# A change to a kernel

A Trainium2 kernel in raw Bass. Each change is traced through the code before it is run; then its result is given, and at the end why.

## The inputs

From the reference program:

~~~python
kernel_name = 'mk_seq_preln_d2_jaxref_r8_a732f0'
~~~

The reference program's inputs, by name, type and shape:

~~~text
L0_attn_resid_pre: float32 [2, 512, 256]
L0_attn_W_Q: float32 [16, 256, 128]
L0_attn_W_K: float32 [16, 256, 128]
L0_attn_W_V: float32 [16, 256, 128]
L0_attn_W_O: float32 [16, 128, 256]
L0_attn_b_Q: float32 [16, 128]
L0_attn_b_K: float32 [16, 128]
L0_attn_b_V: float32 [16, 128]
L0_attn_b_O: float32 [256]
L0_ffn_gate_weight: float32 [16, 256]
L0_ffn_expert_bias: float32 [16]
L0_ffn_gate_proj: float32 [16, 128, 256]
L0_ffn_up_proj: float32 [16, 128, 256]
L0_ffn_down_proj: float32 [16, 256, 128]
L0_ffn_shared_gate: float32 [128, 256]
L0_ffn_shared_up: float32 [128, 256]
L0_ffn_shared_down: float32 [256, 128]
L1_attn_q_w: float32 [256, 256]
L1_attn_k_w: float32 [256, 256]
L1_attn_v_w: float32 [256, 256]
L1_attn_q_b: float32 [256]
L1_attn_k_b: float32 [256]
L1_attn_v_b: float32 [256]
L1_attn_out_w: float32 [256, 256]
L1_attn_out_b: float32 [256]
L1_ffn_gate_w: float32 [16, 256]
L1_ffn_expert_bias: float32 [16]
L1_ffn_w_gate: float32 [16, 128, 256]
L1_ffn_w_up: float32 [16, 128, 256]
L1_ffn_w_down: float32 [16, 256, 128]
L1_ffn_sw_gate: float32 [128, 256]
L1_ffn_sw_up: float32 [128, 256]
L1_ffn_sw_down: float32 [256, 128]
~~~

## The kernel

This version passes the check below. Parts that the changes do not touch are left out, as marked.

~~~python
from contextlib import ExitStack
import numpy as np
import concourse.bass as bass
from concourse import mybir
ALU = mybir.AluOpType
ACT = mybir.ActivationFunctionType
AX = mybir.AxisListType
F32 = mybir.dt.float32
F32R = mybir.dt.float32r
BF16 = mybir.dt.bfloat16
P = 128
B, S, D = 2, 512, 256
T = B * S
NT = T // P
QT = S // P
DC = D // P
BANK = 512
LN_EPS = 1e-5
H0, DH0 = 16, 128
N0 = B * H0
SCALE0 = float(1.0 / np.sqrt(DH0))
E, I = 16, 128
# ... lines 23 to 28 left out
H1, DH1 = 16, 16
# ... lines 30 to 32 left out
STK = 64
ROWS_S = 3 * DH1
ROWS_M = ROWS_S + 2
PARTS = ((0, 0), (1, 0), (0, 1))
def fp(ap):
    return ap.bitcast(F32)
def build_program(nc, a, out):
    es = ExitStack()
    with es:
        sems = {}
        def sem(name):
            if name not in sems:
                sems[name] = es.enter_context(nc.semaphore(name))
            return sems[name]
        cursor = [(nc.sbuf_base + 31) // 32 * 32]
        def sb(name, shape, dt=F32):
            t = nc.alloc_sbuf_tensor_at(name, shape, dt, offset=cursor[0])
            size = int(np.prod(shape[1:])) * (2 if dt == BF16 else 4)
            cursor[0] += (size + 31) // 32 * 32
            return t
        x = sb("x", [P, NT, D])
        ident = sb("ident", [P, P])
        xn = sb("xn", [P, NT, D])
# ... lines 56 to 58 left out
        aT = sb("aT", [P, DC, T])
# ... lines 60 to 66 left out
        lower4 = sb("lower4", [P, GROUPS * GROUPS])
        ew_raw = sb("ew_raw", [P, 2, 3 * D])
        region = cursor[0]
# ... lines 70 to 76 stand in the diff
        wv = [sb(f"wv_{p}", [P, DC, DH0], F32R) for p in ("hi", "lo")]
        wo_raw = sb("wo_raw", [P, D])
        wo = [sb(f"wo_{p}", [P, D], F32R) for p in ("hi", "lo")]
        q_in = sb("q_in", [P, 2, S])
        q_sw = sb("q_sw", [P, 2, S])
        q_cos = sb("q_cos", [P, 2, S])
        q_sin = sb("q_sin", [P, 2, S])
        q_rot = sb("q_rot", [P, 2, 2, S])
# ... lines 85 to 91 left out
        den = sb("den", [P, QT])
        dene = sb("dene", [P, QT])
# ... lines 94 to 100 stand in the diff
        score = sb("score", [P, NT, E])
        biased = sb("biased", [P, NT, E])
# ... lines 103 to 120 left out
        ew = [sb(f"ew_{p}", [P, 2, 3 * D], F32R) for p in ("hi", "lo")]
# ... lines 122 to 129 left out
        w1_raw = sb("w1_raw", [P, 6, DC, D])
        w1 = [sb(f"w1_{p}", [P, 5, DC, D], F32R) for p in ("hi", "lo")]
# ... lines 132 to 134 left out
        bv1 = sb("bv1", [P, D])
        bo_b = sb("bo_b", [P, D])
        vx = sb("vx", [P, NT, H1, 2 * DH1])
        zst = sb("zst", [P, 2, S])
        znT = sb("znT", [P, QT, 2, 4 * DH1])
        zc = sb("zc", [P, B * DC, S])
# ... lines 141 to 148 left out
        rc, rs, rr = (sb(f"{name}", [P, 2, S]) for name in ("rc", "rs", "rr"))
        qk1 = [sb(f"qk1_{p}", [P, 2, DC, T], F32R) for p in ("hi", "lo")]
# ... lines 151 to 157 stand in the diff
        def wait(eng, name, value):
            if not known(value) or value > 0:
                eng.wait_ge(sem(name), value)
        def valid(n, count):
            return not known(n) or 0 <= n < count
        def ln_stats(dve, k, h):
            tiles = range(h * QT, (h + 1) * QT)
            for t in tiles:
                if k == 0:
                    dve.wait_ge(sem(f"x_ld{h}"), 16)
                else:
                    dve.wait_ge(sem("x_add"), 4 * (k - 1) + t // 2 + 1)
# ... lines 170 to 174 left out
            dve.tensor_scalar(vareps[:, tiles.start:tiles.stop], meanvar[:, tiles.start:tiles.stop, 1], LN_EPS, None,
                              ALU.add).then_inc(sem("ln_var"), 1)
        def ln_xn(dve, k, h):
            dve.wait_ge(sem("ln_rstd"), 2 * k + h + 1)
            for t in range(h * QT, (h + 1) * QT):
                dve.tensor_scalar(xn[:, t, :], x[:, t, :], meanvar[:, t, 0:1], rstd[:, t:t + 1],
                                  ALU.subtract, ALU.mult).then_inc(sem("xn"), 1)
        def ln_low(dve, k, h):
            for c in range(DC):
                g = DC * h + c
                dve.wait_ge(sem("xT_hi"), 2 * DC * k + g + 1)
                dve.tensor_tensor(xT_lo[:, c, h * S:(h + 1) * S], ps[:, 4 + g, :],
                                  fp(xT_hi[:, c, h * S:(h + 1) * S]), ALU.subtract).then_inc(sem("xT_lo"), 1)
# ... lines 188 to 202 left out
        def ln_pe(pe, k, halves=(0, 1)):
            if k == 0:
                pe.wait_ge(sem("ident"), 16)
            for h in halves:
                for c in range(DC):
                    pe.wait_ge(sem("xn"), k * NT + QT * (h + 1))
# ... lines 209 to 217 left out
        def back_pe(pe, name, count, banks, tiles):
            for i, bank in enumerate(banks):
                wait(pe, name, count)
                for t2 in range(2):
                    t = tiles[2 * i + t2]
                    for c in range(DC):
                        last = pe.transpose(ps[:, bank, t2 * D + c * P:t2 * D + (c + 1) * P],
                                            aT[:, c, t * P:(t + 1) * P], ident[:, :])
                last.then_inc(sem("back"), 1)
        def back_dve(dve, done, banks, tiles):
            for i, bank in enumerate(banks):
                dve.wait_ge(sem("back"), done + i + 1)
                t = tiles[2 * i]
                dve.tensor_tensor(x[:, t:t + 2, :], x[:, t:t + 2, :],
                                  ps[:, bank, :].rearrange("p (t d) -> p t d", t=2), ALU.add).then_inc(sem("x_add"), 1)
# ... lines 233 to 237 left out
        def of_tile(n, qi):
            return QT * (n - 1) + QORDER.index(qi) + 1
        def of_pair(n, t):
            return 2 * (n - 1) + t + 1
        def of_group(n, g):
            return len(TGROUP) * (n - 1) + g + 1
        def a0_pe(pe, i):
            if valid(i + 2, N0):
                n = i + 2
                b = n // H0 if known(n) else batch[0]
                wait(pe, "wqk_lo", n + 1)
                wait(pe, "wT_ev", 3 * (n - 2))
                for t in range(2):
                    for j in range(3 * DC):
                        c, (pw, px) = j // 3, PARTS[j % 3]
                        last = pe.matmul(ps[:, 5 + t, :], wqk[pw][:, t, c, :], (xT_hi, xT_lo)[px][:, c, b * S:(b + 1) * S],
                                         start=j == 0, stop=j == 3 * DC - 1)
                    last.then_inc(sem("q_ps"), 1)
            if valid(i + 1, N0):
                n = i + 1
                wait(pe, "q_rot", 2 * n + 2)
                wait(pe, "v_ev", n)
                wait(pe, "v0", n)
                for qi in QORDER:
                    wait(pe, "sgn", of_tile(n, qi))
                    bank, col = SPOT[qi]
                    pe.matmul(ps[:, bank, col:col + P * (qi + 1)], q_rot[:, par(1), 0, qi * P:(qi + 1) * P],
# ... lines 265 to 276 stand in the diff
                wait(pe, "w", QT * n + QT)
# ... lines 278 to 284 stand in the diff
                            kc = (QT - 1 - qi + j) * P
                            last = pe.transpose(ps[:, bank, col + (qi - j) * P:col + (qi - j + 1) * P],
                                                w[:, qi, kc:kc + P], ident[:, :])
                    last.then_inc(sem("wT_ps"), 1)
            if valid(i + 1, N0):
                n = i + 1
                b = n // H0 if known(n) else batch[0]
                wait(pe, "wv_lo", n + 1)
                wait(pe, "sgn", of_tile(n + 1, 3))
                for j in range(3 * DC):
                    c, (pw, px) = j // 3, PARTS[j % 3]
                    last = pe.matmul(ps[:, 2, :], wv[pw][:, c, :], (xT_hi, xT_lo)[px][:, c, b * S:(b + 1) * S],
                                     start=j == 0, stop=j == 3 * DC - 1)
                last.then_inc(sem("v_ps"), 1)
            if valid(i, N0):
# ... lines 300 to 302 left out
                for j in range(QT):
                    last = pe.matmul(ps[:, 7, j * P:S], v0[:, j * P:(j + 1) * P], wT[:, j, j * P:S],
                                     start=j == 0, stop=j == QT - 1, skip_group_check=True)
                last.then_inc(sem("pv"), 1)
            if valid(i + 1, N0):
# ... lines 308 to 312 left out
        def a0_act(act, i):
            if valid(i + 2, N0):
# ... lines 315 to 321 stand in the diff
            if valid(i + 3, N0):
                n = i + 3
# ... lines 324 to 326 left out
            if valid(i + 1, N0):
                n = i + 1
                for qi in QORDER:
# ... lines 330 to 334 left out
                    src = ps[:, bank, col:col + P * (qi + 1)]
                    act.activation(sabs[:, qi, ROW[qi]], src, ACT.Abs, scale=SCALE0).then_inc(sem("sabs"), 1)
                    wait(act, "w", of_tile(n - 1, qi))
                    act.activation(sgn[:, par(1), qi, ROW[qi]], src, ACT.Sign).then_inc(sem("sgn"), 1)
            if valid(i, N0):
# ... lines 340 to 347 left out
            if valid(i, N0):
# ... lines 349 to 351 left out
                act.activation(wo[0][:, :], wo_raw[:, :], ACT.Copy).then_inc(sem("wo_hi"), 1)
            if valid(i + 1, N0):
# ... lines 354 to 356 left out
                act.activation(vT[:, :], ps[:, 2, :], ACT.Identity,
                               bias=bqkv0[:, 2, bass.ds(n, 1)]).then_inc(sem("v_ev"), 1)
            if valid(i + 1, N0):
                n = i + 1
                for qi in QORDER:
                    wait(act, "nmax", of_tile(n + 1, qi))
                    wait(act, "w", of_tile(n, qi))
                    act.activation(ex[:, qi, ROW[qi]], sabs[:, qi, ROW[qi]], ACT.Exp,
                                   bias=nmax[:, qi:qi + 1]).then_inc(sem("ex"), 1)
            if valid(i, N0):
# ... lines 367 to 369 left out
                act.activation(z0[0][:, :], ps[:, 7, :], ACT.Copy).then_inc(sem("z_hi"), 1)
            if valid(i + 1, N0):
# ... lines 372 to 375 left out
            if valid(i + 2, N0):
                n = i + 2
                wait(act, "wv_ld", 16 * (n + 1))
# ... lines 379 to 406 stand in the diff
                dve.tensor_tensor(z0[1][:, :], ps[:, 7, :], fp(z0[0][:, :]), ALU.subtract).then_inc(sem("z_lo"), 1)
            if valid(i + 1, N0):
                n = i + 1
                wait(dve, "causal", 2 * n + 2)
                for qi in QORDER:
                    wait(dve, "ex", of_tile(n + 1, qi))
                    dve.scalar_tensor_tensor(out=ex[:, qi, ROW[qi]], in0=sgn[:, par(1), qi, ROW[qi]], scalar=0.0,
                                             in1=ex[:, qi, ROW[qi]], op0=ALU.not_equal, op1=ALU.mult,
                                             accum_out=den[:, qi:qi + 1]).then_inc(sem("den"), 1)
                wait(dve, "den", 4 * n + 4)
                dve.tensor_scalar(dene[:, :], den[:, :], 1e-6, None, ALU.add).then_inc(sem("dene"), 1)
                wait(dve, "dene", n + 1)
                dve.reciprocal(rden[:, :], dene[:, :]).then_inc(sem("rden"), 1)
            if valid(i + 1, N0):
# ... lines 421 to 423 left out
                for qi in QORDER:
                    dve.scalar_tensor_tensor(out=w[:, qi, ROW[qi]], in0=ex[:, qi, ROW[qi]], scalar=rden[:, qi:qi + 1],
                                             in1=sgn[:, par(1), qi, ROW[qi]], op0=ALU.mult, op1=ALU.mult).then_inc(sem("w"), 1)
        def a0_pool(pool, i):
            if valid(i + 3, N0):
                n = i + 3
# ... lines 430 to 435 stand in the diff
                pool.sem_inc(sem("signed"), 1)
                for t in (sabs, sgn[:, par(1)]):
                    diag = t[:, :, S - P:S]
                    pool.affine_select(out=diag, in_=diag, compare_op=ALU.is_ge, fill=0.0, base=0,
                                       pattern=[[0, QT], [-1, P]], channel_multiplier=1).then_inc(sem("causal"), 1)
# ... lines 441 to 449 stand in the diff
                pool.tensor_tensor(wo[1][:, :], wo_raw[:, :], fp(wo[0][:, :]), ALU.subtract).then_inc(sem("wo_lo"), 1)
            if valid(i + 2, N0):
                n = i + 2
                wait(pool, "wv_hi", n + 1)
                pool.tensor_tensor(wv[1][:, :, :], wv_raw[:, :, :], fp(wv[0][:, :, :]),
                                   ALU.subtract).then_inc(sem("wv_lo"), 1)
        def a0_sp(sp, i):
            def head(n):
                return n % H0 if known(n) else n - batch[0] * H0
            if valid(i + 2, N0):
                n = i + 2
                for t in range(2):
# ... lines 462 to 485 stand in the diff
            while i <= N0:
                if i in LOOPS0:
                    last, batch[0] = LOOPS0[i]
                    with eng.Fori(i // 2, last // 2) as r:
                        for k in range(2):
                            odd[0] = 1 - k
                            step(eng, 2 * r + 1 + k)
                    i = last + 1
# ... lines 494 to 535 stand in the diff
        GATE_UP = slice(0, 2 * D)
        DOWN = slice(2 * D, 3 * D)
        PER_LAYER = {"gw_ld": 16, "ebias_ld": 32, "ew_ld_0": 16 * (M + 1) // 2, "ew_ld_1": 16 * (M // 2),
                     "cwb_0": 16 * (E // 2), "cwb_1": 16 * (E // 2 - 1), "cwb_first": 2, "cwb_first_ps": 2, "cw_st": 32, "cwT": 2, "logits": 2, "scoreT": 2, "cwT_ps": NT, "gu": 2 * E, "gu_ps": 4 * M}
        ONCE = ("gw_hi", "gw_lo", "score_ps", "cw")
        TWICE = ("guw", "hid_hi", "hid_lo", "y", "silu")
        def wait_f(eng, f, name, value):
            if not known(value) or value > 0:
                eng.wait_ge(sem(name), value + f * PER_LAYER.get(name, 1 if name in ONCE else 2 * M if name in TWICE else M))
        def ffn_steps(eng, step):
            for m in range(2 * PAIR_LOOP[0]):
                step(m, m // 2, m % 2)
            with eng.Fori(*PAIR_LOOP) as r:
                for p in range(2):
                    step(2 * r + p, r, p)
            for m in range(2 * PAIR_LOOP[1], M + 1):
# ... lines 552 to 556 left out
        def ffn_sp(sp, f):
            sp.dma_start(gw_raw[:, :, :], a[f"gw{f}"]).then_inc(sem("gw_ld"), 16)
            sp.dma_start(ebias[:, :], a[f"ebias{f}"].partition_broadcast(P)).then_inc(sem("ebias_ld"), 16)
            sp.dma_start(lower4[:, :], a["lower4"].partition_broadcast(P)).then_inc(sem("ebias_ld"), 16)
            for m in range(2):
                sp.dma_start(ew_raw[:, m, :], a[f"ew{f}"][m]).then_inc(sem(f"ew_ld_{m}"), 16)
        def ffn_sp_run(sp, f):
            def load(m, p):
                src = a[f"ew{f}"][m + 2]
                wait_f(sp, f, "down_lo", m + 1)
                sp.dma_start(ew_raw[:, p, :], src).then_inc(sem(f"ew_ld_{p}"), 16)
# ... lines 568 to 572 left out
            def step(m, k, p):
                if not known(m) or 0 < m < M - 1:
                    src = cw_dram[f][bass.ds(m, 1), :].rearrange("e t -> (e t)").partition_broadcast(P)
                    wait_f(sp, f, "guw", 2 * m)
# ... lines 577 to 582 stand in the diff
                pe.wait_ge(sem("xT_lo"), DC * (2 * (2 * f + 1) + h + 1))
                for j in range(3 * DC):
                    c, (pw, px) = j // 3, PARTS[j % 3]
                    last = pe.matmul(ps[0:E, 2 + h, :], gw[pw][:, c, :], half_of((xT_hi, xT_lo)[px][:, c, :], h),
# ... lines 587 to 593 left out
            def weights():
                wait_f(pe, f, "cw", 1)
                for t in range(NT):
                    last = pe.transpose(ps[:, 2 + t // QT, t % QT * P:(t % QT + 1) * P],
                                        cw[:, t, 0:1].broadcast_to([P, P]), ident[:, :])
# ... lines 599 to 605 left out
            def gate_up(m, p, h):
                if known(m) and (m, h) == (2, 1):
# ... lines 608 to 610 left out
                if known(m) and m == 1:
# ... lines 612 to 614 left out
                for u in range(2):
                    for j in range(3 * DC):
                        c, (pw, px) = j // 3, PARTS[j % 3]
                        col = (u * DC + c) * P
                        last = pe.matmul(ps[:, 4 + 2 * h + u, :], ew[pw][:, p, col:col + P],
                                         half_of((xT_hi, xT_lo)[px][:, c, :], h), start=j == 0, stop=j == 3 * DC - 1)
                    last.then_inc(sem("gu_ps"), 1)
            def down(m, p, h):
# ... lines 623 to 625 left out
                first, end = known(m) and m == 0, known(m) and m == M - 1
                for c in range(DC):
                    for j, (pw, px) in enumerate(PARTS):
                        col = DOWN.start + c * P
                        last = pe.matmul(ps[:, 2 * h + c, :], ew[pw][:, p, col:col + P], hid[px][:, h, :],
                                         start=first and j == 0, stop=end and j == 2, skip_group_check=True)
                last.then_inc(sem("y"), 1)
            def step(m, k, p):
                for h in range(2):
                    if not known(m) or m < M and (m, h) != (2, 0):
                        gate_up(m, p, h)
                    if known(m) and m == 0 and h == 0:
                        logits(1)
                        scores()
                    if known(m) and m == 1 and h == 1:
                        gate_up(2, 0, 0)
                        weights()
                    if not known(m) or m > 0:
                        down(m - 1, 1 - p, h)
            ln_pe(pe, 2 * f + 1, (0,))
            wait_f(pe, f, "gw_lo", 1)
            logits(0)
# ... lines 648 to 654 stand in the diff
                act.activation(half_of(cwT, h), ps[0:E, 2 + h, :], ACT.Sigmoid).then_inc(sem("scoreT"), 1)
            def gate(m, h):
                wait_f(act, f, "gu_ps", 4 * m + 2 * h + 1)
                if known(m) and m == 1:
# ... lines 659 to 666 left out
            def step(m, k, p):
                runs = not known(m) or m < M
                if runs:
                    gate(m, 0)
                if not known(m) or m > 0:
                    hidden(m - 1, 1)
                if runs:
                    gate(m, 1)
                    if known(m) and m == 1:
# ... lines 676 to 680 left out
            for h in range(2):
                wait_f(act, f, "y", of_half(M, h))
                for c in range(DC):
                    act.activation(half_of(aT[:, c, :], h), ps[:, 2 * h + c, :], ACT.Copy).then_inc(sem("aT"), 1)
        def ffn_pool(pool, f):
# ... lines 686 to 689 left out
            def weighted(m, k, p, h):
# ... lines 691 to 696 left out
                pool.tensor_tensor(guw[:, h, :], gu[:, h, :], half_of(cwb[:, p, :], h),
                                   ALU.mult).then_inc(sem("guw"), 1)
# ... lines 699 to 711 left out
            def begin():
                wait_f(pool, f, "gw_hi", 1)
                pool.tensor_tensor(gw[1][:, :, :], gw_raw[:, :, :], fp(gw[0][:, :, :]), ALU.subtract).then_inc(sem("gw_lo"), 1)
# ... lines 715 to 722 left out
        def ffn_dve(dve, f):
# ... lines 724 to 730 left out
            def gated(m, h):
                wait_f(dve, f, "silu", of_half(m + 1, h))
                wait_f(dve, f, "gu_ps", 4 * m + 2 * h + 2)
                if known(m) and m == 0:
                    dve.tensor_tensor(guw[:, h, :], silu[:, h, :], ps[:, 5 + 2 * h, :], ALU.mult).then_inc(sem("guw"), 1)
                else:
                    if not known(m) or m > 1:
                        wait_f(dve, f, "guw", of_half(m, h))
                    dve.tensor_tensor(gu[:, h, :], silu[:, h, :], ps[:, 5 + 2 * h, :], ALU.mult).then_inc(sem("gu"), 1)
            def hidden(m, h):
                wait_f(dve, f, "hid_hi", of_half(m + 1, h))
                dve.tensor_tensor(hid[1][:, h, :], guw[:, h, :], fp(hid[0][:, h, :]), ALU.subtract).then_inc(sem("hid_lo"), 1)
            def step(m, k, p):
                runs, split = not known(m) or m < M, not known(m) or m + 1 < M
                if runs:
                    gated(m, 0)
                if not known(m) or m > 0:
# ... lines 748 to 750 left out
                if known(m) and m < 2:
                    next(route)
                if runs:
                    gated(m, 1)
                    high(m, k, p, "down", DOWN)
                    if known(m) and m == 1:
                        next(route)
                    hidden(m, 0)
                if known(m) and m == 0:
# ... lines 760 to 763 left out
                high(0, 0, 0, "gate", GATE_UP)
            route = ffn_route(dve, f)
# ... lines 766 to 772 stand in the diff
            ln_stats(dve, 2 * f + 1, 1)
            ln_low(dve, 2 * f + 1, 0)
            ln_xn(dve, 2 * f + 1, 1)
            ln_low(dve, 2 * f + 1, 1)
            ffn_steps(dve, step)
# ... lines 778 to 784 stand in the diff
                ins.then_inc(sem(f"route{f}"), 1)
                done[0] += 1
            def prev():
                dve.wait_ge(sem(f"route{f}"), done[0])
            def ranked(count, n, value, gt, eq, lower, rank):
                of_j = value.unsqueeze(2).broadcast_to([P, count, n, n])
                of_i = value.unsqueeze(3).broadcast_to([P, count, n, n])
# ... lines 792 to 795 left out
                then(dve.tensor_tensor(eq, eq, lower.unsqueeze(1).broadcast_to([P, count, n * n]), ALU.mult))
                prev()
                then(dve.tensor_tensor(gt, gt, eq, ALU.add))
                prev()
                then(dve.tensor_reduce(rank.rearrange("p (t i) -> p t i", i=n), sq[0], AX.X, ALU.add))
# ... lines 801 to 805 left out
            then(dve.tensor_tensor(biased[:, :, :], score[:, :, :], ebias[:, :].unsqueeze(1).broadcast_to([P, NT, E]), ALU.add))
# ... lines 807 to 856 left out
            dve.scalar_tensor_tensor(out=cw[:, :, :], in0=chosen[:, :, :], scalar=ROUTE_SCALE[f],
                                     in1=wrec[:, :].unsqueeze(2).broadcast_to([P, NT, E]),
                                     op0=ALU.mult, op1=ALU.mult).then_inc(sem("cw"), 1)
# ... lines 860 to 894 left out
        def turn_order():
# ... lines 896 to 912 left out
            return order + [("y", 2 * QT - 1), ("zT", QUADS - 1), ("zc", B * DC - 1)]
        TURNS = turn_order()
        def turn_bank(kind, n):
            return 8 - TURN_BANKS + TURNS.index((kind, n)) % TURN_BANKS
        def turn_wait(eng, kind, n):
            k = TURNS.index((kind, n)) - TURN_BANKS
# ... lines 919 to 921 left out
            if kind == "y":
                eng.wait_ge(sem("y_add"), n + 1)
            else:
                eng.wait_ge(sem({"max": "max", "taken": "nmT", "zT": "znT", "zc": "zc", "qk": "rs", "v": "v1"}[kind]), n + 1)
        def a1_sp(sp):
            sp.wait_ge(sem("x_add"), 4)
            sp.wait_ge(sem("ones_st"), 16 * 8)
            for part in range(6):
                sp.dma_start(w1_raw[:, part, :, :], a["w1"][:, part]).then_inc(sem(f"w1_ld{part // 2}"), 16)
            for dst, name in ((cos1, "cos1"), (sin1, "sin1")):
# ... lines 932 to 939 stand in the diff
                for part in range(2):
                    if part == 0:
# ... lines 942 to 946 left out
                    for j in range(3):
                        if PARTS[j][t] == part:
                            sp.dma_start(rows[:, j * DH1:(j + 1) * DH1, :],
                                         fp(qk1[part][:, t, mt, h * S:(h + 1) * S])).then_inc(sem("stk_st"), 16)
            def load(n):
                for t, dst in enumerate((qs, ks)):
                    sp.dma_start(fp(dst[:, n % SLOTS, :]), stk_dram[t][n * P:(n + 1) * P, :]).then_inc(sem(f"stage_ld{n % SLOTS}"), 16)
            def maxima(quad):
                sp.wait_ge(sem("nmT"), quad + 1)
                for pair in range(2):
                    for part in range(2):
                        sp.dma_start(fp(qs[ROWS_S + part:P:STK, (2 * quad + pair) % SLOTS, :]),
                                     fp(nmT[part * 16 + pair * 8:part * 16 + pair * 8 + 8, quad % 2, :])
# ... lines 960 to 973 left out
            for quad in range(QUADS):
# ... lines 975 to 983 left out
                if quad == 1:
                    stack(7)
                    sp.wait_ge(sem("stk_st"), 16 * 3 * 8)
                    sp.wait_ge(sem("x_add"), 8)
                    ffn_sp(sp, 1)
        def a1_pe(pe):
# ... lines 990 to 1009 left out
            def maximum(n):
                quad, j, qi = tile_at(n)
                slot, rows = head_rows(quad, j, ROWS_S)
# ... lines 1013 to 1051 left out
            def scores(n):
                s, j = divmod(n, HEADS)
                quad, kt = divmod(s, QT)
                slot_at, rows = head_rows(quad, j, ROWS_M)
# ... lines 1056 to 1060 left out
            def pv(s, j):
# ... lines 1062 to 1069 left out
                pe.matmul(ps[2 * DH1 * j:2 * DH1 * (j + 1), PV_BANK, :], vx[:, t, hd, :], e1[:, s % 2 * HEADS + j, :],
                          start=kt == 0, stop=kt == QT - 1, skip_group_check=True).then_inc(sem("pv1"), 1)
# ... lines 1072 to 1113 left out
            pe.wait_ge(sem("zc"), B * DC)
# ... lines 1115 to 1168 left out
        def a1_pool(pool):
# ... lines 1170 to 1176 left out
            for g in range(len(GROUPS1)):
# ... lines 1178 to 1183 left out
                pool.tensor_tensor(rr[:, g % 2, :], rc[:, g % 2, :], rs[:, g % 2, :], ALU.add).then_inc(sem("rr"), 1)
                if g >= LOW_DVE:
                    low(g)
            pool.wait_ge(sem("bo_ld"), 16)
            pool.wait_ge(sem("xn"), 3 * NT)
            for h in range(B):
                pool.tensor_tensor(x[:, h * QT:(h + 1) * QT, :], x[:, h * QT:(h + 1) * QT, :],
                                   bo_b[:, :].unsqueeze(1).broadcast_to([P, QT, D]), ALU.add).then_inc(sem("x_bo"), 1)
        def a1_dve(dve):
# ... lines 1193 to 1198 left out
            def group_half(g, sw, bank):
                t, mt, h = GROUPS1[g]
                dst, table = ((rc, cos1), (rs, sin1))[sw]
                dve.wait_ge(sem("qk1_ps"), 2 * g + sw + 1)
                wait(dve, "rr", g - 1)
                dve.scalar_tensor_tensor(out=dst[:, g % 2, :], in0=ps[:, bank, :],
                                         scalar=b1[:, 2 * t + sw, mt:mt + 1], in1=table[:, :],
                                         op0=ALU.add, op1=ALU.mult).then_inc(sem("rs"), 1)
            def v_pair(v, bank):
                dve.wait_ge(sem("v1_ps"), v + 1)
                dve.tensor_tensor(vx[:, 2 * v:2 * v + 2, :, 0:DH1],
                                  ps[:, bank, :].rearrange("p (t h d) -> p t h d", t=2, h=H1),
                                  bv1[:, :].rearrange("p (h d) -> p h d", h=H1).unsqueeze(1).broadcast_to([P, 2, H1, DH1]),
                                  ALU.add).then_inc(sem("v1"), 1)
# ... lines 1213 to 1225 left out
            def normal(quad):
# ... lines 1227 to 1231 left out
                dve.tensor_tensor(znT[:, :, quad % 2, :].rearrange("p i (j d) -> p i j d", j=HEADS), zt[:, :, :, 0:DH1],
                                  rd[:, :, :].unsqueeze(3).broadcast_to([P, QT, HEADS, DH1]), ALU.mult).then_inc(sem("znT"), 1)
# ... lines 1234 to 1243 left out
            def y_add(t, bank):
                dve.wait_ge(sem("y1"), t + 1)
                dve.tensor_tensor(x[:, t, :], x[:, t, :], ps[:, bank, 0:D], ALU.add).then_inc(sem("y_add"), 1)
                if t % 2 == 1:
                    dve.wait_ge(sem("y_add"), t + 1)
                    dve.sem_inc(sem("x_add"), 1)
# ... lines 1250 to 1260 left out
            for s in range(STEPS):
                for j in range(HEADS):
                    slot(s, j)
                if TAIL_Y <= s < TAIL_Y + QT:
                    t = s - TAIL_Y
                    if t == 0:
                        dve.wait_ge(sem("x_bo"), B)
# ... lines 1268 to 1270 left out
        def a1_end_dve(dve):
            for t in range(QT):
                dve.wait_ge(sem("y1"), QT + t + 1)
                dve.tensor_tensor(x[:, QT + t, :], x[:, QT + t, :], ps[:, tail_bank(t), 0:D], ALU.add).then_inc(sem("y_add"), 1)
                if t % 2 == 1:
                    dve.wait_ge(sem("y_add"), QT + t + 1)
                    dve.sem_inc(sem("x_add"), 1)
        block = es.enter_context(nc.Block())
        @block.sync
        def _(sp):
            def x_load(h):
                sp.dma_start(x[:, h * QT:(h + 1) * QT, :], a["x"].rearrange("(t p) d -> p t d", p=P)[:, h * QT:(h + 1) * QT, :]
                             ).then_inc(sem(f"x_ld{h}"), 16)
            x_load(0)
# ... lines 1285 to 1295 stand in the diff
            for h in range(2):
                sp.wait_ge(sem("x_add"), 4 * 4 - 2 + 2 * h)
                sp.dma_start(out.rearrange("(t p) d -> p t d", p=P)[:, h * QT:(h + 1) * QT, :],
                             x[:, h * QT:(h + 1) * QT, :]).then_inc(sem("out"), 16)
            sp.wait_ge(sem("out"), 32)
# ... lines 1301 to 1309 stand in the diff
            ffn_pe(pe, 1)
# ... lines 1311 to 1318 stand in the diff
            a1_act(act)
            ln_act(act, 3)
# ... lines 1321 to 1331 stand in the diff
            ffn_dve(dve, 1)
# ... lines 1333 to 1340 stand in the diff
            ffn_pool(pool, 1)
def _rope_tables():
# ... lines 1343 to 1345 left out
    cos0, sin0 = np.repeat(np.cos(f0), 2, 0), np.repeat(np.sin(f0), 2, 0)
    sin0[0::2] *= -1.0
# ... lines 1348 to 1351 left out
    return cos0, sin0, cos1, sin1
def _layout(i):
# ... lines 1354 to 1356 left out
    d = {"x": i["L0_attn_resid_pre"].reshape(T, D), "ident": np.eye(P, dtype=np.float32)}
    d["cos0"], d["sin0"], d["cos1"], d["sin1"] = _rope_tables()
    def heads(wt):
        return wt.reshape(H0, DC, P, DH0).transpose(0, 2, 1, 3)
    d["wqk0"] = np.stack([heads(i["L0_attn_W_Q"]), heads(i["L0_attn_W_K"])], axis=2)
    d["wv0"] = heads(i["L0_attn_W_V"])
    d["wo0"] = i["L0_attn_W_O"].reshape(H0, DH0, D)
    bias = np.stack([i["L0_attn_b_Q"], i["L0_attn_b_K"], i["L0_attn_b_V"]])
    d["bqkv0"] = np.tile(bias.transpose(2, 0, 1), (1, 1, B))
    d["bo0"] = i["L0_attn_b_O"].reshape(DC, P).T
# ... lines 1367 to 1377 left out
    swap = (np.arange(D) // DH1) * DH1 + (np.arange(D) + DH1 // 2) % DH1
# ... lines 1379 to 1395 left out
~~~

## The check

Each version is built for the chip and then run in the instruction-level simulator with its race detector on. The run must end, and the outputs must be finite and agree with the reference within bounds. A version can fail by a data race, a semaphore race, a deadlock, NaN or inf, wrong values, a read of memory that it has not written, or a refusal by the build. The simulator fills memory that was never written with NaN and refuses most reads of bytes that still belong to an earlier tile. The race detector takes semaphore waits and drains, with what follows from them, as order. Queue order serves between TensorE's matmuls and transposes, except in the row-tile case below; on another engine it does not order a compute instruction's write after an earlier compute instruction's read, whatever the distance. It also counts as data races, when nothing orders them, two engines on one PSUM bank and 32-partition quadrant, reads included; two matmuls from different row tiles of one tiling mode into one bank and quadrant; and two Pool instructions in which different Q7 cores both read or both write the same 16 partitions, the cores being counted from each operand's start partition. A wait on an engine's compute instruction covers its earlier compute instructions. Most reads of SBUF or PSUM bytes last written under another tensor's name are refused, padding included.

## Change 1, to the kernel above

~~~diff
--- before.py
+++ after.py
@@ -70,7 +70,7 @@
         cos0 = sb("cos0", [P, S])
         sin0 = sb("sin0", [P, S])
         bqkv0 = sb("bqkv0", [P, 3, N0])
-        bo0 = sb("bo0", [P, DC])
+        bo0_b = sb("bo0_b", [P, D])
         wqk_raw = sb("wqk_raw", [P, 2, DC, DH0])
         wqk = [sb(f"wqk_{p}", [P, 2, DC, DH0], F32R) for p in ("hi", "lo")]
         wv_raw = sb("wv_raw", [P, DC, DH0])
@@ -94,7 +94,6 @@
         rden = sb("rden", [P, QT])
         wT = sb("wT", [P, QT, S])
         z0 = [sb(f"z0_{p}", [P, S], F32R) for p in ("hi", "lo")]
-        zero_r = sb("zero_r", [P, S], F32R)
         ones_r = sb("ones_r", [P, S], F32R)
         l0_end = cursor[0]
         gw = [sb(f"gw_{p}", [P, DC, E], F32R) for p in ("hi", "lo")]
@@ -151,7 +150,7 @@
         assert cursor[0] <= nc.sbuf_usable_end
         ps = es.enter_context(nc.psum_tensor("ps", [P, 8, BANK], F32))
         cw_dram = [nc.dram_tensor(f"cw_dram{k}", (E, T), F32).ap() for k in range(2)]
-        bo_dram = nc.dram_tensor("bo_dram", (D,), F32).ap()
+        bo_dram = [nc.dram_tensor(f"bo_dram{k}", (D,), F32).ap() for k in range(2)]
         stk_dram = [nc.dram_tensor(f"stk_{t}", (N1 * P, S), F32).ap() for t in ("q", "k")]
         def known(v):
             return isinstance(v, int)
@@ -265,12 +264,15 @@
                               q_rot[:, par(1), 1, 0:P * (qi + 1)], start=True, stop=True).then_inc(sem("s"), 1)
             if valid(i - 1, N0):
                 n = i - 1
+                first = known(n) and n % H0 == 0
                 wait(pe, "z_lo", n + 1)
                 wait(pe, "wo_lo", n + 1)
-                for c in range(DC):
+                if first and n > 0:
+                    wait(pe, "x_add", 2)
+                for t in range(QT):
                     for j, (pw, pz) in enumerate(PARTS):
-                        last = pe.matmul(ps[:, c, :], wo[pw][:, c * P:(c + 1) * P], z0[pz][:, :],
-                                         start=False, stop=j == 2, skip_group_check=True)
+                        last = pe.matmul(ps[:, t // 2, t % 2 * D:(t % 2 + 1) * D], z0[pz][:, t * P:(t + 1) * P], wo[pw][:, :],
+                                         start=first and t % 2 == 0 and j == 0, stop=j == 2, skip_group_check=True)
                 last.then_inc(sem("o"), 1)
             if valid(i, N0):
                 n = i
@@ -278,7 +280,7 @@
                 wait(pe, "z_lo", n)
                 for g, js in enumerate(TGROUP):
                     if g:
-                        wait(pe, "q_ev", of_pair(min(n + 3, N0) if known(n) else n + 3, g - 1))
+                        wait(pe, "q_cos", of_pair(min(n + 3, N0) if known(n) else n + 3, g - 1))
                     for j in js:
                         bank, col = TSPOT[j]
                         for qi in range(j, QT):
@@ -315,7 +317,6 @@
                 n = i + 2
                 for t in range(2):
                     wait(act, "q_ps", of_pair(n + 1, t))
-                    wait(act, "q_cos", of_pair(n, t))
                     wait(act, "q_sin", of_pair(n, t))
                     act.activation(q_in[:, t, :], ps[:, 5 + t, :], ACT.Identity,
                                    bias=bqkv0[:, t, bass.ds(n, 1)]).then_inc(sem("q_ev"), 1)
@@ -379,28 +380,19 @@
                 wait(act, "v_ps", n)
                 act.activation(wv[0][:, :, :], wv_raw[:, :, :], ACT.Copy).then_inc(sem("wv_hi"), 1)
         def a0_dve(dve, i):
-            def rotated(t):
-                n = i + 2
-                wait(dve, "q_cos", of_pair(n + 1, t))
-                wait(dve, "q_sin", of_pair(n + 1, t))
-                wait(dve, "s", QT * (n - 1))
-                dve.tensor_tensor(q_rot[:, par(2), t, :], q_cos[:, t, :], q_sin[:, t, :], ALU.add).then_inc(sem("q_rot"), 1)
             if valid(i + 2, N0):
                 n = i + 2
                 for t in range(2):
                     wait(dve, "q_ev", of_pair(n + 1, t))
                     wait(dve, "q_rot", of_pair(n, t))
-                    dve.tensor_tensor(q_cos[:, t, :], q_in[:, t, :], cos0[:, :], ALU.mult).then_inc(sem("q_cos"), 1)
+                    dve.scalar_tensor_tensor(out=q_cos[:, t, :], in0=ps[:, 5 + t, :], scalar=bqkv0[:, t, bass.ds(n, 1)],
+                                             in1=cos0[:, :], op0=ALU.add, op1=ALU.mult).then_inc(sem("q_cos"), 1)
             if valid(i + 1, N0):
                 n = i + 1
                 wait(dve, "causal", 2 * n + 1)
                 for qi in QORDER:
                     dve.tensor_reduce(nmax[:, qi:qi + 1], sabs[:, qi, ROW[qi]], AX.X, ALU.max,
                                       negate=True).then_inc(sem("nmax"), 1)
-            if valid(i + 2, N0):
-                rotated(0)
-            if valid(i + 2, N0):
-                rotated(1)
             if valid(i, N0):
                 n = i
                 wait(dve, "z_hi", n + 1)
@@ -430,6 +422,12 @@
                 wait(pool, "wqk_hi", n + 1)
                 pool.tensor_tensor(wqk[1][:, :, :, :], wqk_raw[:, :, :, :], fp(wqk[0][:, :, :, :]),
                                    ALU.subtract).then_inc(sem("wqk_lo"), 1)
+            if valid(i + 2, N0):
+                n = i + 2
+                for t in range(2):
+                    wait(pool, f"swap{t}", 32 * (n + 1))
+                    wait(pool, "q_rot", of_pair(n, t))
+                    pool.tensor_tensor(q_sin[:, t, :], q_sw[:, t, :], sin0[:, :], ALU.mult).then_inc(sem("q_sin"), 1)
             if valid(i + 1, N0):
                 n = i + 1
                 wait(pool, "sgn", QT * n + QT)
@@ -441,9 +439,10 @@
             if valid(i + 2, N0):
                 n = i + 2
                 for t in range(2):
-                    wait(pool, f"swap{t}", 32 * (n + 1))
-                    wait(pool, "q_rot", of_pair(n, t))
-                    pool.tensor_tensor(q_sin[:, t, :], q_sw[:, t, :], sin0[:, :], ALU.mult).then_inc(sem("q_sin"), 1)
+                    wait(pool, "q_cos", of_pair(n + 1, t))
+                    wait(pool, "q_sin", of_pair(n + 1, t))
+                    wait(pool, "s", QT * (n - 1))
+                    pool.tensor_tensor(q_rot[:, par(2), t, :], q_cos[:, t, :], q_sin[:, t, :], ALU.add).then_inc(sem("q_rot"), 1)
             if valid(i, N0):
                 n = i
                 wait(pool, "wo_hi", n + 1)
@@ -462,24 +461,24 @@
                     wait(sp, "q_ev", of_pair(n + 1, t))
                     for o in range(2):
                         sp.dma_start(q_sw[o:P:2, t, :], q_in[1 - o:P:2, t, :]).then_inc(sem(f"swap{t}"), 16)
-            if valid(i + 1, N0):
-                n = i + 1
+            if valid(i, N0):
+                n = i
                 src = a["wo0"][head(n)]
                 wait(sp, "wo_lo", n)
                 sp.dma_start(wo_raw[:, :], src).then_inc(sem("wo_ld"), 16)
+            if valid(i + 2, N0):
+                n = i + 2
+                src = a["wv0"][head(n)]
+                wait(sp, "wv_lo", n)
+                sp.dma_start(wv_raw[:, :, :], src).then_inc(sem("wv_ld"), 16)
             if valid(i + 4, N0):
                 n = i + 4
                 src = a["wqk0"][head(n)]
                 wait(sp, "wqk_lo", n)
                 sp.dma_start(wqk_raw[:, :, :, :], src).then_inc(sem("wqk_ld"), 16)
-            if valid(i + 3, N0):
-                n = i + 3
-                src = a["wv0"][head(n)]
-                wait(sp, "wv_lo", n)
-                sp.dma_start(wv_raw[:, :, :], src).then_inc(sem("wv_ld"), 16)
         batch = [0]
         odd = [0]
-        LOOPS0 = {1: (H0 - 6, 0), H0 + 1: (N0 - 6, 1)}
+        LOOPS0 = {3: (H0 - 6, 0), H0 + 3: (N0 - 6, 1)}
         def par(ahead):
             return (odd[0] + ahead) % 2
         def a0_steps(eng, step, at=None, i=-4):
@@ -494,42 +493,44 @@
                 else:
                     odd[0] = i % 2
                     step(eng, i)
-                    if at and i in (H0, N0):
-                        at(eng, i // H0 - 1)
+                    if at:
+                        at(eng, i)
                     i += 1
-        def a0_between_sp(sp, b):
-            if b > 0:
+        def a0_at_sp(sp, i):
+            if i == 2:
+                for k in range(2):
+                    sp.dma_start(bo_dram[k].rearrange("(c p) -> c p", p=P), a[f"bo{k}"].rearrange("p c -> c p"),
+                                 allow_slow_non_contiguous=True).then_inc(sem("bo_st"), 16)
+            if i == H0 - 4:
+                sp.wait_ge(sem("bo_st"), 32)
+                sp.dma_start(bo0_b[:, :], bo_dram[0].partition_broadcast(P)).then_inc(sem("bo0_ld"), 16)
+            if i == H0:
+                ffn_sp(sp, 0)
+        def ones_sp(sp, t, g):
+            rows = stk_dram[t].rearrange("(b h r) s -> b h r s", b=B, r=STK)
+            sp.wait_ge(sem("ones"), 1)
+            for h in range(B):
+                sp.dma_start(rows[h, g * H1 // 2:(g + 1) * H1 // 2, ROWS_S:STK, :],
+                             fp(ones_r[:, :])).then_inc(sem("ones_st"), 16)
+        def a0_at_pool(pool, i):
+            if i == H0 - 2:
+                pool.wait_ge(sem("bo0_ld"), 16)
+                pool.wait_ge(sem("xn"), NT)
+            if i in (H0 - 2, H0 - 1):
+                h = i - (H0 - 2)
+                pool.tensor_tensor(x[:, h * QT:(h + 1) * QT, :], x[:, h * QT:(h + 1) * QT, :],
+                                   bo0_b[:, :].unsqueeze(1).broadcast_to([P, QT, D]), ALU.add).then_inc(sem("x_bo0"), 1)
+        def a0_at_dve(dve, i):
+            if i not in (H0, N0):
                 return
-            ffn_sp(sp, 0)
-        def a1_early_sp(sp):
-            sp.wait_ge(sem("ones"), 1)
-            for t in range(2):
-                rows = stk_dram[t].rearrange("(b h r) s -> b h r s", b=B, r=STK)
-                for g in range(DC):
-                    for h in range(B):
-                        sp.dma_start(rows[h, g * H1 // 2:(g + 1) * H1 // 2, ROWS_S:STK, :],
-                                     fp(ones_r[:, :])).then_inc(sem("ones_st"), 16)
-            sp.dma_start(bo_dram.rearrange("(c p) -> c p", p=P), a["bo1"].rearrange("p c -> c p"), allow_slow_non_contiguous=True).then_inc(sem("bo_st"), 16)
-        def a0_zero_pe(pe, b):
-            if b == 0:
-                pe.wait_ge(sem("zero"), 1)
-            else:
-                pe.wait_ge(sem("x_add"), 2 * b)
-            for c in range(DC):
-                pe.matmul(ps[:, c, :], zero_r[:, 0:P], zero_r[:, :], start=True, stop=True, skip_group_check=True)
-        def a0_end_pe(pe, b):
-            back_pe(pe, "aT", 2 * b + 2, (0, 1), range(QT * b, QT * b + QT))
-            if b == 0:
-                a0_zero_pe(pe, 1)
-        def a0_end_act(act, b):
-            act.wait_ge(sem("o"), H0 * (b + 1))
-            for c in range(DC):
-                act.activation(aT[:, c, b * S:(b + 1) * S], ps[:, c, :], ACT.Identity,
-                               bias=bo0[:, c:c + 1]).then_inc(sem("aT"), 1)
-        def a0_end_dve(dve, b):
-            if b == 0:
-                back_dve(dve, 0, (0, 1), range(QT))
-            else:
+            h = i // H0 - 1
+            dve.wait_ge(sem("x_bo0"), h + 1)
+            dve.wait_ge(sem("o"), i)
+            for k in range(2):
+                t = QT * h + 2 * k
+                dve.tensor_tensor(x[:, t:t + 2, :], x[:, t:t + 2, :],
+                                  ps[:, k, :].rearrange("p (t d) -> p t d", t=2), ALU.add).then_inc(sem("x_add"), 1)
+            if i == N0:
                 ln_stats(dve, 1, 0)
         M = E + 1
         PAIR_LOOP = (2, (M - 3) // 2)
@@ -577,6 +578,9 @@
                     sp.dma_start(cwb[:, 1 - p, :], src).then_inc(sem(f"cwb_{1 - p}"), 16)
                 if not known(m) or 0 < m < M - 2:
                     load(m, p)
+                if f == 0 and known(m) and m in (2, 3, M - 3, M - 2):
+                    k = (2, 3, M - 3, M - 2).index(m)
+                    ones_sp(sp, k // 2, k % 2)
             ffn_steps(sp, step)
         def ffn_pe(pe, f):
             def logits(h):
@@ -648,7 +652,7 @@
             ln_pe(pe, 2 * f + 1, (1,))
             ffn_steps(pe, step)
             for h in range(2):
-                back_pe(pe, "aT", 4 * f + 6 + 2 * h, (4 + 2 * h, 5 + 2 * h), range(QT * h, QT * h + QT))
+                back_pe(pe, "aT", 4 * f + 2 + 2 * h, (4 + 2 * h, 5 + 2 * h), range(QT * h, QT * h + QT))
         def ffn_act(act, f):
             for h in range(2):
                 wait_f(act, f, "logits", h + 1)
@@ -766,7 +770,6 @@
             begin()
             if f == 0:
                 ln_xn(dve, 1, 0)
-                back_dve(dve, 2, (0, 1), range(QT, 2 * QT))
             else:
                 a1_end_dve(dve)
                 ln_xn(dve, 3, 0)
@@ -778,7 +781,7 @@
             if f == 0:
                 w1_high(dve)
             for h in range(2):
-                back_dve(dve, 4 * f + 4 + 2 * h, (4 + 2 * h, 5 + 2 * h), range(QT * h, QT * h + QT))
+                back_dve(dve, 4 * f + 2 * h, (4 + 2 * h, 5 + 2 * h), range(QT * h, QT * h + QT))
         def ffn_route(dve, f):
             done = [1]
             def then(ins):
@@ -932,8 +935,7 @@
                 sp.dma_start(dst[:, :], a[name]).then_inc(sem("tab1"), 16)
             sp.dma_start(b1[:, :, :], a["b1"]).then_inc(sem("tab1"), 16)
             sp.dma_start(bv1[:, :], a["bv1"].partition_broadcast(P)).then_inc(sem("tab1"), 16)
-            sp.wait_ge(sem("bo_st"), 16)
-            sp.dma_start(bo_b[:, :], bo_dram.partition_broadcast(P)).then_inc(sem("bo_ld"), 16)
+            sp.dma_start(bo_b[:, :], bo_dram[1].partition_broadcast(P)).then_inc(sem("bo_ld"), 16)
             def stack(g):
                 t, mt, h = GROUPS1[g]
                 rows = stk_dram[t].rearrange("(b h r) s -> b h r s", b=B, r=STK)[h, mt * H1 // 2:(mt + 1) * H1 // 2]
@@ -1285,11 +1287,10 @@
             sp.dma_start(ident[:, :], a["ident"]).then_inc(sem("ident"), 16)
             a0_sp(sp, -4)
             x_load(1)
-            for dst, name in ((cos0, "cos0"), (sin0, "sin0"), (bo0, "bo0")):
+            for dst, name in ((cos0, "cos0"), (sin0, "sin0")):
                 sp.dma_start(dst[:, :], a[name]).then_inc(sem("tab0"), 16)
             sp.dma_start(bqkv0[:, :, :], a["bqkv0"]).then_inc(sem("tab0"), 16)
-            a0_steps(sp, a0_sp, a0_between_sp, -3)
-            a1_early_sp(sp)
+            a0_steps(sp, a0_sp, a0_at_sp, -3)
             ffn_sp_run(sp, 0)
             a1_sp(sp)
             ffn_sp_run(sp, 1)
@@ -1301,9 +1302,8 @@
         @block.tensor
         def _(pe):
             ln_pe(pe, 0)
-            a0_zero_pe(pe, 0)
             pe.wait_ge(sem("xT_lo"), 2 * DC)
-            a0_steps(pe, a0_pe, a0_end_pe)
+            a0_steps(pe, a0_pe)
             ffn_pe(pe, 0)
             ln_pe(pe, 2)
             a1_pe(pe)
@@ -1311,8 +1311,8 @@
         @block.scalar
         def _(act):
             ln_act(act, 0)
-            act.wait_ge(sem("tab0"), 64)
-            a0_steps(act, a0_act, a0_end_act)
+            act.wait_ge(sem("tab0"), 48)
+            a0_steps(act, a0_act)
             ln_act(act, 1)
             ffn_act(act, 0)
             ln_act(act, 2)
@@ -1321,11 +1321,10 @@
             ffn_act(act, 1)
         @block.vector
         def _(dve):
-            dve.memset(zero_r[:, :].bitcast(F32), 0.0).then_inc(sem("zero"), 1)
             dve.memset(ones_r[:, :].bitcast(F32), 1.0).then_inc(sem("ones"), 1)
             ln_dve(dve, 0)
-            dve.wait_ge(sem("tab0"), 64)
-            a0_steps(dve, a0_dve, a0_end_dve)
+            dve.wait_ge(sem("tab0"), 48)
+            a0_steps(dve, a0_dve, a0_at_dve)
             ffn_dve(dve, 0)
             ln_dve(dve, 2)
             a1_dve(dve)
@@ -1333,8 +1332,8 @@
         @block.gpsimd
         def _(pool):
             ln_pool(pool, 0)
-            pool.wait_ge(sem("tab0"), 64)
-            a0_steps(pool, a0_pool)
+            pool.wait_ge(sem("tab0"), 48)
+            a0_steps(pool, a0_pool, a0_at_pool)
             ffn_pool(pool, 0)
             ln_pool(pool, 2)
             a1_pool(pool)
~~~

### Trace

1. The hunks, in order.
   - `bo0` [P,DC] becomes `bo0_b` [P,D], and `zero_r` [P,S] goes.
   - `bo_dram` becomes a pair.
   - The output projection now puts tokens on PSUM partitions: stationary `z0`, moving `wo`, banks 0 and 1, `start` on the first matmul of a bank, wait `x_add` 2.
   - The transposes wait on `q_cos` in place of `q_ev`.
   - ACT drops its `q_cos` wait.
   - DVE `q_cos` reads `ps[:, 5 + t, :]` instead of `q_in`, and `rotated` leaves DVE.
   - Pool runs `q_sin` earlier and takes `q_rot`.
   - SP reorders the `wo` and `wv` loads, and `LOOPS0` starts at 3 and H0+3.
   - The between-batch functions are replaced: `bo_st`, `bo0_ld`, `x_bo0`, the DVE adds, and `ones_sp` inside the FFN.
   - The `aT` and `back` constants fall by 4. `tab0` becomes 48.

2. Space. `bo0_b` adds 1024 bytes against 32 for `bo0`, and `zero_r` frees 2048. The L0 region shrinks.

3. Projection flags. For n=0, t=0, j=0 `start` is true and writes bank 0 columns 0:256. The Trainium skill's PSUM page says this clears the bits of the whole bank on the quadrants written, so t=1 (columns 256:512, no start) overwrites and then accumulates. t=2 starts bank 1 and t=3 follows. Output is [128,256], stationary 128 columns, moving 256. `first` needs a known n: n=0 comes at i=1 and n=16 at i=17, both outside the loops 3..10 and 19..26. At n=16 `wait(pe, "x_add", 2)` covers both DVE reads of batch 0. These banks are sound.

4. Loop bounds. `Fori(1, 5)` gives r=1..4 and steps 3..10; `Fori(9, 13)` gives 19..26. The farthest lookahead i+4 is 14 and 30, inside its own batch. Calls at 2, 12, 14, 15, 16 and 32 are all static steps.

5. Residual adds. Pool waits `bo0_ld` 16 and `xn` 8, so DVE's reads of x for the norm are done. DVE waits `x_bo0` h+1 and `o` 16 or 32; `o` reaches i in PE step i. `x_add` goes to 2 and then 4, which `ln_stats` k=1 asks for (1,2 and 3,4). Closed.

6. Counts. `aT` now comes only from the FFN: f=0 needs 2 and 4, f=1 needs 6 and 8, matching `4 * f + 2 + 2 * h`. `back` bases 0,2,4,6 match two per half. `tab0` is cos0, sin0, bqkv0: 48. `ones_sp` runs at m=2,3,14,15, two DMAs each, so `ones_st` reaches 128. `bo_st` 32 is waited for on SP before either broadcast load.

7. Pool's `q_rot`. It waits `q_cos` and `q_sin` of the head, and `s` 4*(n-1), so the last reader of that parity buffer, head n-2, is done. DVE waits `q_rot` of_pair(n,t) before overwriting `q_cos`; Pool waits the same before `q_sin`. ACT's wait on `q_sin` of_pair(n,t) covers the swap DMAs' reads of `q_in`. No cycle appears: `s` for head n is in PE step n-1, after that `q_rot`.

8. DVE's new operand. `in0=ps[:, 5 + t, :]` is one PSUM tensor, `cos0` is in SBUF, and the scalar is a [P,1] slice of `bqkv0`; this is legal for VectorE. DVE's `q_ev` wait places its read after ACT's read of the same bank. What places it before PE's next write of banks 5 and 6?

9. Steady state. PE step i writes head i+2 into banks 5 and 6 and must follow `q_cos` of head i+1. In step i-1 the transposes, n=i-1, wait `q_cos` of_pair(i+2, g-1) for g=1 and 2, which counts head i+1. For i=5 that is of_pair(7,0)=13 and of_pair(7,1)=14: head 6. That holds whenever step i-1 has `valid(i, N0)` true, so from step 1 on.

10. First trips. At step -2 PE writes head 0 into banks 5 and 6, and no other block of that step is valid. At step -1 PE begins at once with head 1:
    - `wait(pe, "wqk_lo", n + 1)` is `wqk_lo` ≥ 2.
    - `wait(pe, "wT_ev", 3 * (n - 2))` has value -3 and is not emitted.
    - The matmul into `ps[:, 5, :]` follows with `start=True`.

    The `q_rot` ≥ 2 wait, which would cover `q_cos` of head 0, stands after these matmuls.

11. Does `wqk_lo` ≥ 2 imply DVE's read of head 0? The second increment is Pool's for head 1 in step -2, at n=i+3. It waits `wqk_hi` 2 and stands before Pool's `q_sin` and `q_rot` of head 0. `wqk_hi` for head 1 is made by ACT in step -2 after both `q_in` activations of head 0. So ACT's reads of banks 5 and 6 are covered, which sufficed when ACT was the only reader. DVE's `q_cos` for head 0 only waits on `q_ev`; its `q_rot` waits have values -1 and 0 and vanish. No printed wait on this chain asks for a `q_cos` or any DVE product. ACT's lines 324 to 326, around `wqk_hi`, are left out and cannot be quoted, but they are untouched by the diff and predate DVE's reading of the bank.

12. Can the order come from elsewhere? SP's `wqk` load for head 1 waits `wqk_lo` 1 only. Before step -1 PE has waited on LN products alone, and those precede all of `a0_dve`. Hence the DVE read of bank 5 (`q_cos` head 0) and PE's write of head 1 into bank 5 are unordered, and the same holds for bank 6.

13. Step 0 repeats it. Head 2 waits `wqk_lo` 3, and `wT_ev` 0 is dropped. Pool's `wqk_lo` for head 2 follows its `q_rot` of head 0, not of head 1. DVE's `q_cos` of head 1 is likewise not on the printed chain.

14. Weighing. Accumulation, residual and counter changes trace through. The move of `q_cos` to PSUM leaves the first heads without an order between a DVE read and a PE write of one bank and quadrant, because the replacement wait sits in a block that is skipped before step 0. The Trainium skill says the hardware does not arbitrate such a collision, and the detector counts it on happens-before grounds whatever the timing. The forecast is a data race on PSUM banks 5 and 6 at startup; only the unseen ACT lines leave doubt.

Verdict before the run: it fails with a data race (chance of passing: 14 in 100).

### Result

The version failed with a data race.

~~~text
PsumBankConflict: PSUM bank conflict (core 0): PE WRITE(ps) and the earlier DVE READ(ps) both use PSUM bank 5, partitions 0-31, and nothing orders them: the earlier instruction is DVE instruction #32 and engine PE is only synchronized with DVE instructions through #31.
Prior Instruction I-6966 : DVE TensorScalarPtr wait:S[q_ev]>=1 out=[dt.float32@q_cos_79_set:[[1024, 128], [1, 512]]] in=[dt.float32@ps_set+2560:[[4096, 128], [1, 512]], dt.float32@bqkv0_66_set:[[96, 128], [1, 1]], dt.float32@cos0_64_set:[[512, 128], [1, 512]]] op0=AluOpType.add reverse0=False op1=AluOpType.mult reverse1=False apply_transpose=False is_tensor_scalar_addr=False is_scalar_tensor_tensor=True is_tensor_tensor_scan=False negate_second_output=False  update:S[q_cos]++1
Current Instruction I-870 :  PE Matmult wait:S[wqk_lo]>=2 out=[dt.float32@ps_set+2560:[[4096, 128], [1, 512]]] in=[dt.float32r@xT_hi_52_set:[[2048, 128], [1, 512]], dt.float32r@wqk_hi_69_set:[[512, 128], [1, 128]]] start_tensor_calc=True stop_tensor_calc=False tile_size=(128, 128) tile_position=(0, 0) 
~~~

## Trying a fix

Steps 10 to 13 found this: the message's PE Matmult, waiting only for wqk_lo>=2, is head 1 in bank 5, and the DVE TensorScalarPtr, #32, is q_cos of head 0, one past PE's #31. PE needs q_cos of head n-1 before each write; step 13's repeat and bank 6 need it too.

~~~diff
--- before.py
+++ after.py
@@ -248,4 +248,5 @@
                 wait(pe, "wT_ev", 3 * (n - 2))
                 for t in range(2):
+                    wait(pe, "q_cos", of_pair(n, t))
                     for j in range(3 * DC):
                         c, (pw, px) = j // 3, PARTS[j % 3]
~~~

For n=0 the values are -1 and 0, so nothing is emitted; for n=1 they are 1 and 2, exactly the DVE reads of head 0 in banks 5 and 6, which themselves follow ACT's reads through q_ev. DVE makes them one step earlier, from products PE has already issued, so no cycle appears. In the loops the wait repeats what the transposes already ask for. The remaining risk is a second fault in left-out lines or in the reused L0 region. Chance of passing: 83 in 100.

The patched version passed the check.

The run confirms that with the waits the check finds no race, deadlock or wrong value; the patched version was not run on a chip. The patch cures the fault: each write of banks 5 and 6 from head 1 on now follows DVE's read of the previous head. It keeps the whole change and gives up only a startup overlap, PE running ahead of DVE's `q_cos`. No printed line shows another place to mend.

## Why change 1 failed

The deciding rule is the check's: two engines on one PSUM bank and quadrant, reads included, need an order between them. In the passing kernel `q_cos` read `q_in` in SBUF, so DVE did not touch these banks here. The PSUM page of the Trainium skill says hardware does not arbitrate: overlap raises `PSUM_COLLISION` and readers mostly get wrong data. On a chip the run would be harmed if the accesses overlap; it was not run there.

The trace in hindsight. The forecast was right. Step 10 decided it by running head 1 at step -1 and finding only `wqk_lo` ≥ 2 left; step 12 then named bank 5 and both accesses. Step 11 rested partly on left-out ACT lines; the message settles that doubt. The claims for head 2 in step 13 and for bank 6 in step 12 were not reached by the failing run. The patched version has the waits there too, so its pass does not show what those places do without them. One sentence of step 12 is too broad: before step -1 PE has waited not on LN products alone but also on `ident` and, at step -2, on `wqk_lo` ≥ 1. Neither follows a `q_cos`, so the step's conclusion stands.

To carry over. When an operation's input moves from an SBUF copy to the PSUM bank itself, check that the next write of that bank and quadrant by another engine is ordered after the new reader, by its own wait or through others, in the first trips too, where waits with values of zero or less vanish and guarding blocks are skipped.
